# A change to a kernel

A Trainium2 kernel in raw Bass for eight cores. Each change is traced through the code before it is run; then its result is given, and at the end why.

## The inputs

From the reference program:

~~~python
kernel_name = 'mk_seq_postln_d1_jaxref_1024_b865d0'
~~~

The reference program's inputs, by name, type and shape, before any split over the cores:

~~~text
L0_attn_hidden_states: float32 [8, 4096, 1024]
L0_attn_W_qkv: float32 [2048, 1024]
L0_attn_conv_w: float32 [2048, 1, 4]
L0_attn_W_z: float32 [1024, 1024]
L0_attn_W_b: float32 [16, 1024]
L0_attn_W_a: float32 [16, 1024]
L0_attn_dt_bias: float32 [16]
L0_attn_A_log: float32 [16]
L0_attn_norm_weight: float32 [64]
L0_attn_W_out: float32 [1024, 1024]
L0_ffn_w_gate: float32 [4096, 1024]
L0_ffn_w_up: float32 [4096, 1024]
L0_ffn_w_down: float32 [1024, 4096]
~~~

## The kernel

This version passes the check below. Parts that the changes do not touch are left out, as marked.

~~~python
import numpy as np
from contextlib import ExitStack
import concourse.bass as bass
import concourse.mybir as mybir
# ... lines 5 to 11 stand in the diff
D = 1024
NH = 16
NJ = 8
DK = 64
DV = 64
CONV = 2048
INNER = 4096
C = 128
# ... lines 20 to 25 stand in the diff
    NCH = NGR * CPG
    NTT = seq_len // 128
    nc = bass.Bass("TRN2", target_bir_lowering=False)
    x_d = nc.dram_tensor("x", [seq_len, D], F32, kind="ExternalInput").ap()
    wqkv_d = nc.dram_tensor("wqkv", [CONV, D], F32, kind="ExternalInput").ap()
    convw_d = nc.dram_tensor("convw", [CONV, 4], F32, kind="ExternalInput").ap()
    wz_d = nc.dram_tensor("wz", [D, D], F32, kind="ExternalInput").ap()
    wba_d = nc.dram_tensor("wba", [32, D], F32, kind="ExternalInput").ap()
# ... lines 34 to 36 left out
    wout_d = nc.dram_tensor("wout", [D, D], F32, kind="ExternalInput").ap()
    wg_d = nc.dram_tensor("wg", [INNER, D], F32, kind="ExternalInput").ap()
    wu_d = nc.dram_tensor("wu", [INNER, D], F32, kind="ExternalInput").ap()
    wd_d = nc.dram_tensor("wd", [D, INNER], F32, kind="ExternalInput").ap()
    out_d = nc.dram_tensor("out", [seq_len, D], F32, kind="ExternalOutput").ap()
    x1_d = nc.dram_tensor("x1s", [seq_len, D], F32, kind="Internal").ap()
    wdt_d = nc.dram_tensor("wdts", [INNER, D], BF16, kind="Internal").ap()
    bc_d = nc.dram_tensor("bcast", [1, 4096], F32, kind="Internal").ap()
    bc2_d = nc.dram_tensor("bcast2", [1, 64], F32, kind="Internal").ap()
    es = ExitStack()
    def sem(name):
        return es.enter_context(nc.semaphore(name))
    def sbt(name, shape, dt):
        return es.enter_context(nc.sbuf_tensor(name, shape, dt))
    def pst(name, shape, dt):
        return es.enter_context(nc.psum_tensor(name, shape, dt))
# ... lines 53 to 120 left out
    s_om = sem("out_mm")
    s_ov = sem("out_v")
    s_n1 = sem("v_ln_stat")
# ... lines 124 to 163 stand in the diff
    mask_incl = sbt("mask_incl", [128, 128], F32)
    mask_str = sbt("mask_str", [128, 128], F32)
# ... lines 166 to 168 left out
    onecol = sbt("onecol", [128, 1], F32)
    eps5c = sbt("eps5c", [128, 1], F32)
    eps6c = sbt("eps6c", [128, 1], F32)
    cstat = sbt("cstat", [128, 16], F32)
    pbig = pst("pbig", [128, 2048], F32)
    psolA = pst("psolA", [128, 512], F32)
    psolB = pst("psolB", [128, 512], F32)
    psolC = pst("psolC", [128, 512], F32)
    pmisc = pst("pmisc", [128, 512], F32)
    pbbf = pbig[:].bitcast(BF16)
    esA = ExitStack()
    def sA(name, shape, dt):
        return esA.enter_context(nc.sbuf_tensor(name, shape, dt))
# ... lines 182 to 230 left out
    x1t = otm
    esA.close()
# ... lines 233 to 256 stand in the diff
        return qkvs[p0:p0 + 64, oc * 528 + 16 + c0: oc * 528 + 16 + c1]
    def ksl(j, c0, c1):
        oc = 4 + j // 2
        p0 = (j % 2) * 64
        return qkvs[p0:p0 + 64, oc * 528 + 16 + c0: oc * 528 + 16 + c1]
# ... lines 262 to 270 left out
        return pw[:, (2 * i) * 128:(2 * i + 1) * 128]
    def pwo(i):
# ... lines 273 to 287 stand in the diff
        e.dma_start(out=nw_rep[:], in_=nw_d.partition_broadcast(128).squeeze(1)).then_inc(s_ld0, 16)
        n = 0
        for (O, dst, stride) in ((CONV, wqkvT, CONV), (32, wbaT, 32), (D, wzT, D), (D, woutT, D)):
            for r in range(max(1, O // 128)):
# ... lines 292 to 296 left out
                src, w = (stgba, 32) if O == 32 else (stg, 128)
                for ic in range(8):
                    e.dma_start(out=dst[:, ic * stride + r * 128: ic * stride + r * 128 + w],
                                in_=src[:, ic * 128:(ic + 1) * 128], transpose=True).then_inc(s_wt, 16)
            if O == 32:
                for oc in range(16):
                    e.dma_start(out=convw_sb[:, oc * 4:(oc + 1) * 4],
                                in_=convw_d[oc * 128:(oc + 1) * 128, :]).then_inc(s_cw, 16)
# ... lines 305 to 317 left out
    def sync_p1(e, ci):
# ... lines 319 to 323 left out
        e.dma_start(out=bc2_d[0:1, 0:16], in_=Gtm[127:128, :]).then_inc(s_bcW, 16)
        e.wait_ge(s_bcW, 48 * (ci + 1))
        e.wait_ge(s_lam8, ci)
        e.dma_start(out=GCrep[:], in_=bc2_d[0:1, 0:16].partition_broadcast(128).squeeze(1)).then_inc(s_bcG, 16)
    def sync_rep(e, ci, k):
        off = (k // 2) * 2048 + (k % 2) * 1024
        e.wait_ge(s_et, 4 * ci + k)
        e.dma_start(out=repG[:], in_=bc_d[0:1, off:off + 1024].partition_broadcast(128).squeeze(1)).then_inc(s_rg, 16)
# ... lines 332 to 345 left out
    def sync_hn(e, ci):
        tt = ci % CPG
        e.wait_ge(s_om, 2 * ci)
        e.wait_ge(s_og5, ci + 1)
        for ic in range(8):
# ... lines 351 to 353 left out
    def sync_x1(e, ci):
        e.wait_ge(s_n3, ci + 1)
        e.dma_start(out=x1_d[ci * 128:(ci + 1) * 128, :], in_=x1t[:]).then_inc(s_x1s, 16)
# ... lines 357 to 372 left out
                sync_hn(e, ci)
                sync_x1(e, ci)
# ... lines 375 to 410 stand in the diff
        e.affine_select(out=identB[:], in_=identB[:], compare_op=ALU.not_equal, fill=1.0, base=0,
                        pattern=[[-1, 128]], channel_multiplier=1).then_inc(s_gc, 1)
# ... lines 413 to 426 left out
        e.affine_select(out=mask_str[:], in_=mask_str[:], compare_op=ALU.is_gt, fill=NEG, base=0,
# ... lines 428 to 443 left out
    def pool_phase1(e):
        for g in range(NGR):
            t0 = g * GT
            e.wait_ge(s_hnf, 128 * CPG * g)
# ... lines 448 to 482 stand in the diff
            e.wait_ge(s_wt, 128 * 33)
            e.wait_ge(s_vset, 1)
        e.wait_ge(s_apv, 12 * 4 * g)
        for oc in range(16):
            ps = pbig[:, (oc % 4) * 512:((oc % 4) + 1) * 512]
            n = 32 * g + oc
            if n >= 4:
                e.wait_ge(s_qe, n - 3)
            for ic in range(8):
                r = e.matmul(ps, lhsT=wqkvT[:, ic * CONV + oc * 128: ic * CONV + (oc + 1) * 128],
                             rhs=xfm[:, ic * GT:(ic + 1) * GT], start=(ic == 0), stop=(ic == 7))
            r.then_inc(s_qm, 1)
        for oc in range(16):
            ps = pbig[:, (oc % 4) * 512:((oc % 4) + 1) * 512]
            n = 32 * g + 16 + oc
# ... lines 498 to 525 left out
    def pe_p0(e, ci):
# ... lines 527 to 531 left out
        e.transpose(pbig[0:16, 1664:1792], in_=glb[:, tt * 32 + 16:(tt + 1) * 32],
                    identity=identF[:]).then_inc(s_gT, 1)
# ... lines 534 to 579 left out
    def pe_wave(e, ci, w):
# ... lines 581 to 602 left out
        for i, h in enumerate(hs):
            slot = (h // 4) * 2 + (h % 2)
# ... lines 605 to 620 left out
    def pe_out(e, ci):
        e.wait_ge(s_hnf, 128 * (ci + 1))
        e.wait_ge(s_wo, 2 * ci + 2)
        for oc2 in range(2):
# ... lines 625 to 629 left out
            r.then_inc(s_om, 1)
    def pe_phase1(e):
        e.wait_ge(s_gc, 10)
        for g in range(NGR):
# ... lines 634 to 640 left out
            for tt in range(CPG):
# ... lines 642 to 651 left out
                if nx:
                    pe_solve(e, ci + 1, 0)
# ... lines 654 to 726 stand in the diff
        e.memset(eps6c[:], 1e-6)
        e.wait_ge(s_nega, 1)
        e.tensor_scalar(out=negexpA[:], in0=negexpA[:], scalar1=-1.0, scalar2=None,
                        op0=ALU.mult).then_inc(s_nega2, 1)
        e.wait_ge(s_cw, 256)
        e.wait_ge(s_gc, 10)
        for oc in range(16):
            for j in range(4):
                col = (oc * 4 + j) * 128
                e.tensor_scalar(out=diag[:, col:col + 128], in0=identB[:],
                                scalar1=convw_sb[:, oc * 4 + j:oc * 4 + j + 1], scalar2=None, op0=ALU.mult)
# ... lines 738 to 745 left out
    def v_group(e, g):
        for oc in range(16):
            e.wait_ge(s_qm, 32 * g + 16 + oc + 1)
            e.tensor_copy(out=qkvs[:, oc * 528 + 13: oc * 528 + 16],
                          in_=qkvs[:, oc * 528 + 16 + 509: oc * 528 + 16 + 512]).then_inc(s_halo, 1)
        for tt in range(4):
# ... lines 752 to 756 left out
            e.tensor_add(out=sp_t[:], in0=pmisc[:, 16:32], in1=dtb_rep[:]).then_inc(s_ba1, 1)
# ... lines 758 to 764 left out
            e.tensor_scalar(out=lcol, in0=lcol, scalar1=-1.0, scalar2=None, op0=ALU.mult).then_inc(s_ba5, 1)
    def v_p0(e, ci):
# ... lines 767 to 776 left out
        e.tensor_copy(out=Gtm[:], in_=pbig[0:128, 1792:1808]).then_inc(s_gtm, 1)
# ... lines 778 to 841 left out
    def v_wave(e, ci, w):
# ... lines 843 to 871 left out
        for i, h in enumerate(odd):
            slot = (h // 4) * 2 + (h % 2)
            r = e.tensor_copy(out=Sb2[:, slot * DV:(slot + 1) * DV], in_=pmisc[0:128, i * 64:(i + 1) * 64])
        r.then_inc(s_wsb2, 1)
    def v_gate(e, ci):
# ... lines 877 to 882 left out
        e.tensor_reduce(out=sp_t[:], in_=pscr[:].rearrange("p (h d) -> p h d", h=16),
                        axis=AX.X, op=ALU.add).then_inc(s_og3, 1)
# ... lines 885 to 903 left out
    def v_ln(e, ci):
# ... lines 905 to 919 left out
        e.tensor_scalar(out=x1t[:], in0=x1t[:], scalar1=cstat[:, 2:3], scalar2=cstat[:, 6:7],
                        op0=ALU.subtract, op1=ALU.mult).then_inc(s_n3, 1)
    def v_phase1(e):
        v_setup(e)
        for g in range(NGR):
# ... lines 925 to 935 left out
            for tt in range(CPG):
# ... lines 937 to 956 left out
                v_ln(e, ci)
                if nx:
# ... lines 959 to 1127 stand in the diff
        e.wait_ge(s_vset, 1)
        e.wait_ge(s_nega2, 1)
    def s_group(e, g):
        for oc in range(16):
            ps = pbig[:, (oc % 4) * 512:((oc % 4) + 1) * 512]
            e.wait_ge(s_qm, 32 * g + oc + 1)
            if oc == 0:
                e.wait_ge(s_wmm, 2 * 4 * g)
                e.wait_ge(s_ktv, 192 * 4 * g)
            e.activation(out=qkvs[:, oc * 528 + 16: oc * 528 + 16 + GT], in_=ps, func=AF.Identity).then_inc(s_qe, 1)
        for oc in range(16):
            ps = pbig[:, (oc % 4) * 512:((oc % 4) + 1) * 512]
            e.wait_ge(s_qm, 32 * g + 16 + oc + 1)
            e.wait_ge(s_halo, 16 * g + oc + 1)
            e.activation(out=qkvs[:, oc * 528 + 16: oc * 528 + 16 + GT], in_=ps, func=AF.Silu).then_inc(s_qe, 1)
        e.wait_ge(s_og, 4 * g)
        for tt in range(4):
            for zc in range(2):
                ps = psolA[:] if zc == 0 else psolB[:]
                e.wait_ge(s_zm, 8 * g + 2 * tt + zc + 1)
                e.activation(out=zs[:, tt * 1024 + zc * 512: tt * 1024 + (zc + 1) * 512], in_=ps,
                             func=AF.Silu).then_inc(s_ze, 1)
        for tt in range(4):
# ... lines 1151 to 1171 left out
            e.activation(out=sp_t2[:], in_=pmisc[:, 0:16], func=AF.Relu, scale=-1.0).then_inc(s_ba4, 1)
            e.wait_ge(s_ba5, n + 1)
            e.activation(out=btm[:, tt * 16:(tt + 1) * 16], in_=lcol, func=AF.Exp).then_inc(s_ba6, 1)
# ... lines 1175 to 1185 left out
    def s_eh(e, ci, k):
# ... lines 1187 to 1189 left out
        if k < 2:
            if ci >= 2:
                e.wait_ge(s_wu, 2 * (ci - 1))
            dst = par2(Einc, ci, 2048)
        else:
            e.wait_ge(s_sq, 12 * ci)
            dst = Ebs
        e.activation(out=dst[:, h0 * 128:(h0 + 8) * 128], in_=etmp[:], func=AF.Exp).then_inc(s_ex, 1)
    def s_p7(e, ci):
# ... lines 1199 to 1202 left out
        for h in range(NH):
            o = (h // 2) * 128 + (h % 2) * 64
            e.activation(out=xhead(ci, h)[:, 0:64], in_=vtm[:, o:o + 64], func=AF.Identity,
                         scale=btm[:, tt * 16 + h:tt * 16 + h + 1])
# ... lines 1207 to 1215 left out
    def s_wave(e, ci, w):
# ... lines 1217 to 1220 left out
        for i, h in enumerate(hs):
            r = e.activation(out=kbh[:, i * 64:(i + 1) * 64], in_=kslc(ci, h), func=AF.Identity,
                             scale=par2(EGc, ci, NH)[:, h:h + 1])
# ... lines 1224 to 1236 left out
    def s_gate(e, ci):
# ... lines 1238 to 1244 left out
        e.activation(out=sp_t2[:], in_=sp_t2[:], func=AF.Exp, scale=-0.5).then_inc(s_og4, 1)
    def s_ln(e, ci):
# ... lines 1247 to 1249 left out
        e.activation(out=cstat[:, 6:7], in_=cstat[:, 6:7], func=AF.Exp, scale=-0.5).then_inc(s_n2, 1)
    def s_phase1(e):
        s_setup(e)
        for g in range(NGR):
# ... lines 1254 to 1261 left out
            for tt in range(CPG):
# ... lines 1263 to 1276 left out
                    s_solve(e, ci + 1, 0)
                s_ln(e, ci)
# ... lines 1279 to 1312 stand in the diff
            def _(e):
                sync_phase1(e)
                sync_ffn_weights(e)
                sync_ffn(e)
            @blk.gpsimd
# ... lines 1318 to 1324 stand in the diff
                v_phase1(e)
                v_ffn_weights(e)
# ... lines 1327 to 1368 left out
~~~

## The check

Each version is built for the chip and then run in the instruction-level simulator with its race detector on. The run must end, and the outputs must be finite and agree with the reference within bounds. A version can fail by a data race, a semaphore race, a deadlock, NaN or inf, wrong values, a read of memory that it has not written, or a refusal by the build. The simulator fills memory that was never written with NaN and refuses most reads of bytes that still belong to an earlier tile.

## Change 1, to the kernel above

~~~diff
--- before.py
+++ after.py
@@ -5,7 +5,7 @@
 from concourse.bass_utils import run_bass_kernel_spmd
 F32 = mybir.dt.float32
 BF16 = mybir.dt.bfloat16
-I32 = mybir.dt.int32
+F8 = mybir.dt.float8e4
 AF = mybir.ActivationFunctionType
 ALU = mybir.AluOpType
 AX = mybir.AxisListType
@@ -20,6 +20,7 @@
 GT = 512
 LN8 = float(np.log(8.0))
 NEG = -1e30
+MAGIC = 12582912.0
 def build_nc(seq_len=4096):
     NGR = seq_len // GT
     CPG = GT // C
@@ -124,40 +125,37 @@
     s_n2 = sem("s_ln_rs")
     s_n3 = sem("v_ln_out")
     s_x1s = sem("x1_stored")
-    s_vB = sem("v_sgs0")
-    s_amq = [sem("am_ld0"), sem("am_ld1")]
+    s_amq = [sem("am_ld0"), sem("am_ld1"), sem("am_ld2")]
     s_ams = sem("am_abs")
-    s_amv = sem("am_acc")
+    s_amv = sem("am_rowsum")
     s_amt = sem("am_total_mm")
-    s_amc = sem("am_total_v")
-    s_amw = sem("am_total_st")
-    s_aml = sem("am_total_ld")
     s_srep = sem("v_srep")
-    s_twq = [sem("tw_ld0"), sem("tw_ld1")]
+    s_twq = [sem("tw_ld0"), sem("tw_ld1"), sem("tw_ld2")]
+    s_twa = sem("tw_low")
     s_tw = sem("tw_tern")
     s_twm = sem("tw_transposed")
     s_twc = sem("tw_copied")
-    s_tdq = sem("td_ld")
-    s_td = sem("td_tern")
-    s_tdm = sem("td_transposed")
-    s_tdc = sem("td_copied")
-    s_tds = sem("td_stored")
-    s_wd = [sem("wd_ld0"), sem("wd_ld1"), sem("wd_ld2")]
-    s_x1 = [sem("x1_ld0"), sem("x1_ld1")]
+    s_x1 = [sem("x1_ld0"), sem("x1_ld1"), sem("x1_ld2")]
+    s_xqy = sem("v_xq_scaled")
     s_xq = sem("v_xq")
     s_xqm = sem("xq_transposed")
-    s_xqf = sem("v_xqfm")
-    s_gu = sem("gu_mm")
+    s_xqf = sem("xq_copied")
+    s_g = sem("gate_mm")
+    s_u = sem("up_mm")
     s_sil = sem("s_silu")
     s_h = sem("v_h")
+    s_hmx = sem("v_hmax")
+    s_sc = sem("v_hscale")
+    s_ya = sem("s_hq_scaled")
     s_hq = sem("v_hq")
     s_hqm = sem("hq_transposed")
-    s_hqf = sem("v_hqfm")
+    s_hqf = sem("hq_copied")
     s_dn = sem("down_mm")
-    s_pv = sem("v_post")
-    s_ps = sem("s_post")
+    s_pr = sem("v_resid")
+    s_pv = sem("v_stats")
+    s_ps = sem("p_rstd")
     s_po = sem("v_out")
-    s_o = sem("out_stored")
+    s_o = [sem("out_stored0"), sem("out_stored1")]
     identB = sbt("identB", [128, 128], BF16)
     ishB = sbt("ishB", [128, 128], BF16)
     identF = sbt("identF", [128, 128], F32)
@@ -233,24 +231,36 @@
     esB = ExitStack()
     def sB(name, shape, dt):
         return esB.enter_context(nc.sbuf_tensor(name, shape, dt))
-    wgT = sB("wgT", [128, 8 * INNER], BF16)
-    wuT = sB("wuT", [128, 8 * INNER], BF16)
-    wdk = sB("wdk", [128, 3 * 2048], BF16)
-    tfh = sB("tfh", [128, 1024], F32)
-    x1g = sB("x1g", [128, 2 * 1024], F32)
+    wg8 = sB("wg8", [128, 8 * INNER], F8)
+    wu8 = sB("wu8", [128, 8 * INNER], F8)
+    wd8 = sB("wd8", [128, 32 * D], F8)
+    sgs = sB("sgs", [128, 32], F32)
+    srep = sB("srep", [128, 16], F32)
+    ones = sB("ones", [128, 128], F32)
+    esW = ExitStack()
+    def sW(name, shape, dt):
+        return esW.enter_context(nc.sbuf_tensor(name, shape, dt))
+    wst = [sW("wst%d" % i, [128, 4096], F32) for i in range(3)]
+    wlo = sW("wlo", [128, 4096], BF16)
+    wtn = [sW("wtn%d" % i, [128, 4096], BF16) for i in range(2)]
+    esW.close()
+    x1g = [sB("x1g%d" % i, [128, 1024], F32) for i in range(3)]
+    xqy = sB("xqy", [128, 1024], F32)
     xq = sB("xq", [128, 1024], BF16)
     xqfm = sB("xqfm", [128, 2 * 1024], BF16)
+    sil = sB("sil", [128, 2 * 512], F32)
     h2 = sB("h2", [128, 4096], F32)
-    hqfm = sB("hqfm", [128, 2 * 4096], BF16)
-    sgs = sB("sgs", [128, 8], F32)
-    srep = sB("srep", [128, 8], F32)
-    scl = sB("scl", [128, 24], F32)
-    ot2 = sB("ot2", [128, 1024], F32)
-    tscr = sB("tscr", [128, 4096], BF16)
-    hq = tscr
+    hmx = sB("hmx", [128, 8], F32)
+    hq = sB("hq", [128, 4096], BF16)
+    hqfm = sB("hqfm", [128, 4096], BF16)
+    xsc = sB("xsc", [128, 8], F32)
+    hsc = sB("hsc", [128, 8], F32)
+    ot = [sB("ot%d" % i, [128, 1024], F32) for i in range(2)]
+    bst = sB("bst", [128, 12], F32)
+    lnv = sB("lnv", [128, 8], F32)
+    mgc = sB("mgc", [128, 1], F32)
+    mhalf = sB("mhalf", [128, 1], F32)
     esB.close()
-    hqf32 = hqfm[:].bitcast(F32)[:, 0:4096]
-    wstage = [h2[:], hqf32]
     def qsl(j, c0, c1):
         oc = j // 2
         p0 = (j % 2) * 64
@@ -273,15 +283,19 @@
         return pw[:, (2 * i + 1) * 128:(2 * i + 2) * 128]
     def hcol(buf, h):
         return buf[:, h * 128:(h + 1) * 128]
-    AM = ([(wg_d, 0)] * 8) + ([(wu_d, 1)] * 8) + ([(wd_d.rearrange("a (n b) -> (a n) b", b=1024), 2)] * 8)
-    def am_src(n):
-        wv = AM[n][0]
+    def w_src(n):
         r = n % 8
-        return wv[r * 512:(r + 1) * 512, :].rearrange("(a p) b -> p a b", p=128)
-    def tw_src(n):
-        wv = wg_d if n < 8 else wu_d
+        if n < 16:
+            wv = wg_d if n < 8 else wu_d
+            return wv[r * 512:(r + 1) * 512, :].rearrange("(a p) b -> p a b", p=128)
+        return wd_d[r * 128:(r + 1) * 128, :].rearrange("p (a b) -> p a b", a=4)
+    def w_dst(n, q):
         r = n % 8
-        return wv[r * 512:(r + 1) * 512, :].rearrange("(a p) b -> p a b", p=128)
+        if n < 16:
+            wv = wg8 if n < 8 else wu8
+            row = (r * 4 + q) * 128
+            return wv[:].rearrange("p (i o) -> p i o", i=8)[:, :, row:row + 128]
+        return wd8[:].rearrange("p (k o) -> p k o", k=32)[:, 8 * q:8 * q + 8, r * 128:(r + 1) * 128]
     def sync_weights(e):
         e.dma_start(out=dtb_rep[:], in_=dtb_d.partition_broadcast(128).squeeze(1)).then_inc(s_ld0, 16)
         e.dma_start(out=negexpA[:], in_=alog_d.partition_broadcast(128).squeeze(1)).then_inc(s_ld0, 16)
@@ -375,36 +389,28 @@
     def sync_ffn_weights(e):
         e.wait_ge(s_x1s, 16 * NCH)
         e.wait_ge(s_om, 2 * NCH)
-        for n in range(0, 24, 2):
-            e.wait_ge(s_ams, max(0, n - 1))
-            e.dma_start(out=h2[:].rearrange("p (a b) -> p a b", a=4), in_=am_src(n)).then_inc(s_amq[0], 16)
-        e.wait_ge(s_amc, 1)
-        e.dma_start(out=bc2_d[0:1, 32:35], in_=sgs[0:1, 4:7]).then_inc(s_amw, 16)
-        e.wait_ge(s_amw, 16)
-        e.dma_start(out=srep[:, 0:3], in_=bc2_d[0:1, 32:35].partition_broadcast(128).squeeze(1)).then_inc(s_aml, 16)
-        e.wait_ge(s_ams, 24)
-        for n in range(0, 16, 2):
-            e.wait_ge(s_tw, max(0, n - 1))
-            e.dma_start(out=h2[:].rearrange("p (a b) -> p a b", a=4), in_=tw_src(n)).then_inc(s_twq[0], 16)
-        e.wait_ge(s_tw, 16)
-        for r in range(8):
-            e.wait_ge(s_td, r)
-            e.dma_start(out=h2[:], in_=wd_d[r * 128:(r + 1) * 128, :]).then_inc(s_tdq, 16)
-            e.wait_ge(s_tdc, r + 1)
-            e.dma_start(out=wdt_d[:, r * 128:(r + 1) * 128].rearrange("(a p) b -> p a b", p=128),
-                        in_=hqfm[:, 0:4096].rearrange("p (a b) -> p a b", a=32)).then_inc(s_tds, 16)
+        for n in range(24):
+            if n >= 3:
+                e.wait_ge(s_ams, n - 2)
+            e.dma_start(out=wst[n % 3][:].rearrange("p (a b) -> p a b", a=4), in_=w_src(n)).then_inc(s_amq[n % 3], 16)
+        for n in range(24):
+            e.wait_ge(s_ams, 22 + min(2, n))
+            if n >= 3:
+                e.wait_ge(s_tw, n - 2)
+            e.dma_start(out=wst[n % 3][:].rearrange("p (a b) -> p a b", a=4), in_=w_src(n)).then_inc(s_twq[n % 3], 16)
     def sync_ffn(e):
-        for ti in range(NTT + 1):
-            if ti < NTT:
-                if ti >= 2:
-                    e.wait_ge(s_po, ti - 1)
-                e.dma_start(out=x1g[:, (ti % 2) * 1024:(ti % 2) * 1024 + 1024],
-                            in_=x1_d[ti * 128:(ti + 1) * 128, :]).then_inc(s_x1[ti % 2], 16)
-            if ti >= 1:
-                pi = ti - 1
-                e.wait_ge(s_po, pi + 1)
-                e.dma_start(out=out_d[pi * 128:(pi + 1) * 128, :], in_=ot2[:]).then_inc(s_o, 16)
-        e.wait_ge(s_o, 16 * NTT)
+        e.wait_ge(s_twm, 96)
+        for t in range(NTT + 2):
+            if t < NTT:
+                if t >= 3:
+                    e.wait_ge(s_pr, t - 2)
+                e.dma_start(out=x1g[t % 3][:], in_=x1_d[t * 128:(t + 1) * 128, :]).then_inc(s_x1[t % 3], 16)
+            if t >= 2:
+                p = t - 2
+                e.wait_ge(s_po, p + 1)
+                e.dma_start(out=out_d[p * 128:(p + 1) * 128, :], in_=ot[p % 2][:]).then_inc(s_o[p % 2], 16)
+        e.wait_ge(s_o[0], 16 * (NTT // 2))
+        e.wait_ge(s_o[1], 16 * (NTT // 2))
     def pool_setup(e):
         e.memset(identB[:], 0.0).then_inc(s_gc, 1)
         e.wait_ge(s_gc, 1)
@@ -448,35 +454,11 @@
             for tt in range(4):
                 e.dma_start(out=xbst[:, tt * 1024:(tt + 1) * 1024],
                             in_=x_d[t0 + tt * 128: t0 + (tt + 1) * 128, :]).then_inc(s_xb, 16)
-    def pool_ffn_weights(e):
-        e.wait_ge(s_x1s, 16 * NCH)
-        e.wait_ge(s_om, 2 * NCH)
-        for n in range(1, 24, 2):
-            e.wait_ge(s_ams, max(0, n - 1))
-            e.dma_start(out=hqf32.rearrange("p (a b) -> p a b", a=4), in_=am_src(n)).then_inc(s_amq[1], 16)
-        e.wait_ge(s_ams, 24)
-        for n in range(1, 16, 2):
-            e.wait_ge(s_tw, max(0, n - 1))
-            e.dma_start(out=hqf32.rearrange("p (a b) -> p a b", a=4), in_=tw_src(n)).then_inc(s_twq[1], 16)
-    def pool_wd(e, grp):
-        par = (grp % 3) * 2048
-        e.dma_start(out=wdk[:, par:par + 2048].rearrange("p (a b) -> p a b", a=2),
-                    in_=wdt_d[grp * 256:(grp + 1) * 256, :].rearrange("(a p) b -> p a b", p=128)
-                    ).then_inc(s_wd[grp % 3], 16)
     def pool_ffn(e):
-        e.wait_ge(s_tds, 128)
-        e.wait_ge(s_twm, 16)
-        for pi in range(NTT):
-            e.wait_ge(s_dn, 16 * pi)
-            for grp in range(3):
-                pool_wd(e, grp)
-            for grp in range(13):
-                e.wait_ge(s_dn, 16 * pi + grp + 1)
-                pool_wd(e, grp + 3)
-    def wd_loaded(pi, grp):
-        slot = grp % 3
-        per = (6, 5, 5)[slot]
-        return 16 * (pi * per + grp // 3 + 1)
+        for p in range(NTT):
+            e.wait_ge(s_pv, p + 1)
+            e.tensor_tensor(out=lnv[:, 4 + p % 2:5 + p % 2], in0=lnv[:, 2 + p % 2:3 + p % 2], in1=mhalf[:],
+                            op=ALU.pow).then_inc(s_ps, 1)
     def pe_group(e, g):
         e.wait_ge(s_xf, 512 * (g + 1))
         if g == 0:
@@ -654,73 +636,86 @@
                     pe_solve(e, ci + 1, 1)
     def pe_ffn_weights(e):
         e.wait_ge(s_x1s, 16 * NCH)
-        e.wait_ge(s_amv, 24)
-        e.matmul(pmisc[0:1, 0:3], lhsT=onecol[:], rhs=sgs[:, 0:3], start=True, stop=True).then_inc(s_amt, 1)
-        for n in range(16):
+        e.wait_ge(s_amv, 1)
+        e.matmul(pmisc[:, 0:3], lhsT=ones[:], rhs=sgs[:, 24:27], start=True, stop=True).then_inc(s_amt, 1)
+        e.wait_ge(s_srep, 1)
+        for n in range(24):
             e.wait_ge(s_tw, n + 1)
-            e.wait_ge(s_twc, n)
-            for s_ in range(32):
-                r = e.transpose(pbbf[:, s_ * 128:(s_ + 1) * 128], in_=tscr[:, s_ * 128:(s_ + 1) * 128],
-                                identity=identB[:])
-            r.then_inc(s_twm, 1)
-        for n in range(8):
-            e.wait_ge(s_td, n + 1)
-            e.wait_ge(s_twc, 16)
-            e.wait_ge(s_tdc, n)
-            for kk in range(32):
-                r = e.transpose(pbbf[:, kk * 128:(kk + 1) * 128], in_=tscr[:, kk * 128:(kk + 1) * 128],
-                                identity=identB[:])
-            r.then_inc(s_tdm, 1)
-        e.wait_ge(s_tdc, 8)
-    def pe_down(e, pi):
-        e.wait_ge(s_hqf, pi + 1)
-        e.wait_ge(s_po, pi)
-        for grp in range(16):
-            par = (grp % 3) * 2048
-            e.wait_ge(s_wd[grp % 3], wd_loaded(pi, grp))
-            for a in range(2):
-                kk = grp * 2 + a
-                for oc in range(2):
-                    r = e.matmul(psolA[:] if oc == 0 else psolB[:],
-                                 lhsT=hqfm[:, (pi % 2) * 4096 + kk * 128:(pi % 2) * 4096 + (kk + 1) * 128],
-                                 rhs=wdk[:, par + a * 1024 + oc * 512: par + a * 1024 + (oc + 1) * 512],
-                                 start=(kk == 0), stop=(kk == 31))
-            r.then_inc(s_dn, 1)
+            for q in range(4):
+                f = 4 * n + q
+                if f >= 4:
+                    e.wait_ge(s_twc, f - 3)
+                for i in range(8):
+                    r = e.transpose(pbbf[:, q * 1024 + i * 128: q * 1024 + (i + 1) * 128],
+                                    in_=wtn[n % 2][:, q * 1024 + i * 128: q * 1024 + (i + 1) * 128],
+                                    identity=identB[:])
+                r.then_inc(s_twm, 1)
+    TB = [psolC[:].bitcast(BF16), pmisc[:].bitcast(BF16)]
+    def pe_xt(e, t):
+        e.wait_ge(s_xq, t + 1)
+        if t >= 1:
+            e.wait_ge(s_hqf, 4 * (t - 1))
+        for ic in range(8):
+            r = e.transpose(TB[0][:, ic * 128:(ic + 1) * 128], in_=xq[:, ic * 128:(ic + 1) * 128], identity=identB[:])
+        r.then_inc(s_xqm, 1)
+    def pe_ht(e, t, q):
+        e.wait_ge(s_hq, 4 * t + q + 1)
+        if q >= 2:
+            e.wait_ge(s_hqf, 4 * t + q - 1)
+        elif q == 0:
+            e.wait_ge(s_xqf, min(t + 2, NTT))
+        else:
+            e.wait_ge(s_hqf, 4 * t)
+        for i in range(8):
+            kk = 8 * q + i
+            r = e.transpose(TB[q % 2][:, i * 128:(i + 1) * 128], in_=hq[:, kk * 128:(kk + 1) * 128],
+                            identity=identB[:])
+        r.then_inc(s_hqm, 1)
+    def pe_gu(e, t, cc):
+        n = 8 * t + cc
+        xb = (t % 2) * 1024
+        psg = pbig[:, ((2 * cc) % 4) * 512:(((2 * cc) % 4) + 1) * 512]
+        psu = pbig[:, ((2 * cc + 1) % 4) * 512:(((2 * cc + 1) % 4) + 1) * 512]
+        if n >= 2:
+            e.wait_ge(s_sil, n - 1)
+        for ic in range(8):
+            r = e.matmul(psg, lhsT=xqfm[:, xb + ic * 128: xb + (ic + 1) * 128],
+                         rhs=wg8[:, ic * INNER + cc * 512: ic * INNER + (cc + 1) * 512],
+                         start=(ic == 0), stop=(ic == 7))
+        r.then_inc(s_g, 1)
+        if n >= 2:
+            e.wait_ge(s_h, n - 1)
+        for ic in range(8):
+            r = e.matmul(psu, lhsT=xqfm[:, xb + ic * 128: xb + (ic + 1) * 128],
+                         rhs=wu8[:, ic * INNER + cc * 512: ic * INNER + (cc + 1) * 512],
+                         start=(ic == 0), stop=(ic == 7))
+        r.then_inc(s_u, 1)
+    def pe_down(e, t):
+        e.wait_ge(s_pr, t)
+        for kk in range(32):
+            if kk % 8 == 0:
+                e.wait_ge(s_hqf, 4 * t + kk // 8 + 1)
+            for oc in range(2):
+                r = e.matmul(psolA[:] if oc == 0 else psolB[:], lhsT=hqfm[:, kk * 128:(kk + 1) * 128],
+                             rhs=wd8[:, kk * 1024 + oc * 512: kk * 1024 + (oc + 1) * 512],
+                             start=(kk == 0), stop=(kk == 31))
+        r.then_inc(s_dn, 1)
     def pe_ffn(e):
-        for ti in range(NTT + 1):
-            if ti >= 1:
-                pe_down(e, ti - 1)
-            if ti < NTT:
-                xb = (ti % 2) * 1024
-                e.wait_ge(s_xq, ti + 1)
-                e.wait_ge(s_xqf, ti)
-                for ic in range(8):
-                    r = e.transpose(psolC[:].bitcast(BF16)[:, ic * 128:(ic + 1) * 128],
-                                    in_=xq[:, ic * 128:(ic + 1) * 128], identity=identB[:])
-                r.then_inc(s_xqm, 1)
-                e.wait_ge(s_xqf, ti + 1)
-                for cc in range(8):
-                    psg = pbig[:, ((2 * cc) % 4) * 512:(((2 * cc) % 4) + 1) * 512]
-                    psu = pbig[:, ((2 * cc + 1) % 4) * 512:(((2 * cc + 1) % 4) + 1) * 512]
-                    if cc >= 2:
-                        e.wait_ge(s_h, 8 * ti + cc - 1)
-                    elif ti >= 1:
-                        e.wait_ge(s_hqf, ti)
-                    for ic in range(8):
-                        e.matmul(psg, lhsT=xqfm[:, xb + ic * 128: xb + (ic + 1) * 128],
-                                 rhs=wgT[:, ic * INNER + cc * 512: ic * INNER + (cc + 1) * 512],
-                                 start=(ic == 0), stop=(ic == 7))
-                    for ic in range(8):
-                        r = e.matmul(psu, lhsT=xqfm[:, xb + ic * 128: xb + (ic + 1) * 128],
-                                     rhs=wuT[:, ic * INNER + cc * 512: ic * INNER + (cc + 1) * 512],
-                                     start=(ic == 0), stop=(ic == 7))
-                    r.then_inc(s_gu, 1)
-                e.wait_ge(s_hq, ti + 1)
-                e.wait_ge(s_h, 8 * ti + 8)
-                for kk in range(32):
-                    r = e.transpose(pbbf[:, kk * 128:(kk + 1) * 128], in_=hq[:, kk * 128:(kk + 1) * 128],
-                                    identity=identB[:])
-                r.then_inc(s_hqm, 1)
+        e.wait_ge(s_twc, 96)
+        pe_xt(e, 0)
+        for t in range(NTT):
+            e.wait_ge(s_xqf, t + 1)
+            for cc in range(8):
+                pe_gu(e, t, cc)
+                if t >= 1 and cc < 4:
+                    pe_ht(e, t - 1, cc)
+                if t + 1 < NTT and cc == 5:
+                    pe_xt(e, t + 1)
+            if t >= 1:
+                pe_down(e, t - 1)
+        for q in range(4):
+            pe_ht(e, NTT - 1, q)
+        pe_down(e, NTT - 1)
     def v_setup(e):
         e.memset(onecol[:], 1.0)
         e.memset(eps5c[:], 1e-5)
@@ -959,169 +954,118 @@
                     v_solve(e, ci + 1, 1)
     def v_ffn_weights(e):
         e.wait_ge(s_x1s, 16 * NCH)
-        e.memset(sgs[:], 0.0).then_inc(s_vB, 1)
+        e.memset(ones[:], 1.0)
+        e.memset(mgc[:], MAGIC)
+        e.memset(mhalf[:], -0.5)
+        e.wait_ge(s_ams, 24)
+        e.tensor_reduce(out=sgs[:, 24:27], in_=sgs[:, 0:24].rearrange("p (w n) -> p w n", w=3),
+                        axis=AX.X, op=ALU.add).then_inc(s_amv, 1)
+        e.wait_ge(s_amt, 1)
+        e.tensor_scalar(out=srep[:, 0:3], in0=pmisc[:, 0:3], scalar1=1.0 / (INNER * D), scalar2=1e-5,
+                        op0=ALU.mult, op1=ALU.max)
+        e.drain()
+        e.tensor_scalar(out=srep[:, 3:6], in0=srep[:, 0:3], scalar1=0.5, scalar2=None, op0=ALU.mult)
+        e.tensor_scalar(out=srep[:, 6:9], in0=srep[:, 0:3], scalar1=-0.5, scalar2=None,
+                        op0=ALU.mult).then_inc(s_srep, 1)
+        e.wait_ge(s_srep, 1)
         for n in range(24):
-            col = AM[n][1]
-            e.wait_ge(s_ams, n + 1)
-            if n > 0:
-                e.wait_ge(s_amv, n)
-            e.tensor_add(out=sgs[:, col:col + 1], in0=sgs[:, col:col + 1],
-                         in1=sgs[:, 3 + n % 2:4 + n % 2]).then_inc(s_amv, 1)
-        e.wait_ge(s_amt, 1)
-        e.tensor_copy(out=sgs[0:1, 4:7], in_=pmisc[0:1, 0:3]).then_inc(s_amc, 1)
-        e.wait_ge(s_aml, 16)
-        e.tensor_scalar(out=srep[:, 0:3], in0=srep[:, 0:3], scalar1=1.0 / (INNER * D), scalar2=1e-5,
-                        op0=ALU.mult, op1=ALU.max)
-        e.drain()
-        e.reciprocal(out=srep[:, 3:6], in_=srep[:, 0:3]).then_inc(s_srep, 1)
-        e.wait_ge(s_srep, 1)
-        for n in range(16):
-            dst, sc = (wgT, 3) if n < 8 else (wuT, 4)
-            src = wstage[n % 2]
-            r4 = n % 8
-            e.wait_ge(s_twq[n % 2], 16 * (n // 2 + 1))
-            e.wait_ge(s_twm, n)
-            e.tensor_scalar(out=tscr[:], in0=src, scalar1=srep[:, sc:sc + 1], scalar2=0.5,
-                            op0=ALU.mult, op1=ALU.is_gt)
-            e.tensor_scalar(out=wdk[:, 0:4096], in0=src, scalar1=srep[:, sc:sc + 1], scalar2=-0.5,
-                            op0=ALU.mult, op1=ALU.is_lt)
-            e.drain()
-            e.tensor_sub(out=tscr[:], in0=tscr[:], in1=wdk[:, 0:4096]).then_inc(s_tw, 1)
-            e.wait_ge(s_twm, n + 1)
-            for a in range(4):
-                for ic in range(8):
-                    o = ic * INNER + (r4 * 4 + a) * 128
-                    r = e.tensor_copy(out=dst[:, o:o + 128], in_=pbbf[:, (a * 8 + ic) * 128:(a * 8 + ic + 1) * 128])
-            r.then_inc(s_twc, 1)
-        for n in range(8):
-            e.wait_ge(s_tdq, 16 * (n + 1))
-            e.wait_ge(s_tdm, n)
-            e.tensor_scalar(out=tscr[:], in0=h2[:], scalar1=srep[:, 5:6], scalar2=0.5, op0=ALU.mult, op1=ALU.is_gt)
-            e.tensor_scalar(out=hqfm[:, 4096:8192], in0=h2[:], scalar1=srep[:, 5:6], scalar2=-0.5,
-                            op0=ALU.mult, op1=ALU.is_lt)
-            e.drain()
-            e.tensor_sub(out=tscr[:], in0=tscr[:], in1=hqfm[:, 4096:8192]).then_inc(s_td, 1)
-            e.wait_ge(s_tdm, n + 1)
-            e.wait_ge(s_tds, 16 * n)
-            for kk in range(32):
-                r = e.tensor_copy(out=hqfm[:, kk * 128:(kk + 1) * 128], in_=pbbf[:, kk * 128:(kk + 1) * 128])
-            r.then_inc(s_tdc, 1)
-        e.wait_ge(s_tds, 128)
-    def v_xquant(e, ti):
-        scb = 12 * (ti % 2)
-        xsl = x1g[:, (ti % 2) * 1024:(ti % 2) * 1024 + 1024]
-        tq1 = hqfm[:].bitcast(I32)[:, (ti % 2) * 2048:(ti % 2) * 2048 + 2048]
-        e.wait_ge(s_x1[ti % 2], 16 * (ti // 2 + 1))
-        e.wait_ge(s_xqm, ti)
-        if ti >= 2:
-            e.wait_ge(s_dn, 16 * (ti - 1))
-        e.drain()
-        e.tensor_reduce(out=scl[:, scb:scb + 1], in_=xsl, axis=AX.X, op=ALU.max, apply_absolute_value=True)
-        e.drain()
-        e.tensor_scalar(out=scl[:, scb:scb + 1], in0=scl[:, scb:scb + 1], scalar1=1e-5, scalar2=None, op0=ALU.max)
-        e.drain()
-        e.reciprocal(out=scl[:, scb + 1:scb + 2], in_=scl[:, scb:scb + 1])
-        e.drain()
-        e.tensor_scalar(out=scl[:, scb + 1:scb + 2], in0=scl[:, scb + 1:scb + 2], scalar1=127.0, scalar2=None,
-                        op0=ALU.mult)
-        e.tensor_scalar(out=scl[:, scb + 2:scb + 3], in0=scl[:, scb:scb + 1], scalar1=1.0 / 127.0, scalar2=None,
-                        op0=ALU.mult)
-        e.drain()
-        e.tensor_mul(out=scl[:, scb + 3:scb + 4], in0=scl[:, scb + 2:scb + 3], in1=srep[:, 0:1])
-        e.tensor_mul(out=scl[:, scb + 4:scb + 5], in0=scl[:, scb + 2:scb + 3], in1=srep[:, 1:2])
-        e.drain()
-        e.tensor_scalar(out=tq1[:, 0:1024], in0=xsl, scalar1=scl[:, scb + 1:scb + 2], scalar2=512.5,
-                        op0=ALU.mult, op1=ALU.add)
-        e.drain()
-        e.scalar_tensor_tensor(out=tfh[:], in0=xsl, scalar=scl[:, scb + 1:scb + 2], in1=tq1[:, 0:1024],
-                               op0=ALU.mult, op1=ALU.subtract)
-        e.drain()
-        e.tensor_scalar(out=tfh[:], in0=tfh[:], scalar1=-512.5, scalar2=-1.0, op0=ALU.is_lt, op1=ALU.mult)
-        e.drain()
-        e.scalar_tensor_tensor(out=xq[:], in0=tfh[:], scalar=-512.0, in1=tq1[:, 0:1024],
-                               op0=ALU.add, op1=ALU.add).then_inc(s_xq, 1)
-    def v_mid(e, ti):
-        scb = 12 * (ti % 2)
-        tq1 = hqfm[:].bitcast(I32)[:, (ti % 2) * 2048:(ti % 2) * 2048 + 2048]
-        e.wait_ge(s_xqm, ti + 1)
-        for ic in range(8):
-            r = e.tensor_copy(out=xqfm[:, (ti % 2) * 1024 + ic * 128:(ti % 2) * 1024 + (ic + 1) * 128],
-                              in_=psolC[:].bitcast(BF16)[:, ic * 128:(ic + 1) * 128])
-        r.then_inc(s_xqf, 1)
-        for cc in range(8):
-            psu = pbig[:, ((2 * cc + 1) % 4) * 512:(((2 * cc + 1) % 4) + 1) * 512]
-            e.wait_ge(s_sil, 8 * ti + cc + 1)
-            e.scalar_tensor_tensor(out=h2[:, cc * 512:(cc + 1) * 512], in0=psu, scalar=scl[:, scb + 4:scb + 5],
-                                   in1=ot2[:, (cc % 2) * 512:(cc % 2) * 512 + 512],
-                                   op0=ALU.mult, op1=ALU.mult).then_inc(s_h, 1)
-        e.wait_ge(s_hqm, ti)
-        e.drain()
-        e.tensor_reduce(out=scl[:, scb + 5:scb + 6], in_=h2[:], axis=AX.X, op=ALU.max, apply_absolute_value=True)
-        e.drain()
-        e.tensor_scalar(out=scl[:, scb + 5:scb + 6], in0=scl[:, scb + 5:scb + 6], scalar1=1e-5, scalar2=None,
-                        op0=ALU.max)
-        e.drain()
-        e.reciprocal(out=scl[:, scb + 6:scb + 7], in_=scl[:, scb + 5:scb + 6])
-        e.drain()
-        e.tensor_scalar(out=scl[:, scb + 6:scb + 7], in0=scl[:, scb + 6:scb + 7], scalar1=127.0, scalar2=None,
-                        op0=ALU.mult)
-        for w2 in range(4):
-            hsl = h2[:, w2 * 1024:(w2 + 1) * 1024]
-            e.drain()
-            e.tensor_scalar(out=tq1[:, 0:1024], in0=hsl, scalar1=scl[:, scb + 6:scb + 7], scalar2=512.5,
-                            op0=ALU.mult, op1=ALU.add)
-            e.drain()
-            e.scalar_tensor_tensor(out=tfh[:], in0=hsl, scalar=scl[:, scb + 6:scb + 7], in1=tq1[:, 0:1024],
-                                   op0=ALU.mult, op1=ALU.subtract)
-            e.drain()
-            e.tensor_scalar(out=tfh[:], in0=tfh[:], scalar1=-512.5, scalar2=-1.0, op0=ALU.is_lt, op1=ALU.mult)
-            e.drain()
-            r = e.scalar_tensor_tensor(out=hq[:, w2 * 1024:(w2 + 1) * 1024], in0=tfh[:], scalar=-512.0,
-                                       in1=tq1[:, 0:1024], op0=ALU.add, op1=ALU.add)
-        r.then_inc(s_hq, 1)
-        e.drain()
-        e.scalar_tensor_tensor(out=scl[:, scb + 7:scb + 8], in0=scl[:, scb + 5:scb + 6], scalar=1.0 / 127.0,
-                               in1=srep[:, 2:3], op0=ALU.mult, op1=ALU.mult)
-        e.wait_ge(s_hqm, ti + 1)
-        for kk in range(32):
-            r = e.tensor_copy(out=hqfm[:, (ti % 2) * 4096 + kk * 128:(ti % 2) * 4096 + (kk + 1) * 128],
-                              in_=pbbf[:, kk * 128:(kk + 1) * 128])
-        r.then_inc(s_hqf, 1)
-    def v_post(e, pi):
-        scb = 12 * (pi % 2)
-        pxb = (pi % 2) * 1024
-        e.wait_ge(s_dn, 16 * (pi + 1))
-        e.drain()
-        e.wait_ge(s_o, 16 * pi)
-        e.scalar_tensor_tensor(out=ot2[:, 0:512], in0=psolA[:], scalar=scl[:, scb + 7:scb + 8],
-                               in1=x1g[:, pxb: pxb + 512], op0=ALU.mult, op1=ALU.add)
-        e.scalar_tensor_tensor(out=ot2[:, 512:1024], in0=psolB[:], scalar=scl[:, scb + 7:scb + 8],
-                               in1=x1g[:, pxb + 512: pxb + 1024], op0=ALU.mult, op1=ALU.add)
-        e.drain()
-        e.scalar_tensor_tensor(out=h2[:, 0:1024], in0=ot2[:], scalar=1.0, in1=ot2[:], op0=ALU.mult, op1=ALU.mult)
-        e.drain()
-        e.tensor_reduce(out=scl[:, scb + 8:scb + 9], in_=ot2[:], axis=AX.X, op=ALU.add)
-        e.tensor_reduce(out=scl[:, scb + 9:scb + 10], in_=h2[:, 0:1024], axis=AX.X, op=ALU.add)
-        e.drain()
-        e.tensor_scalar(out=scl[:, scb + 8:scb + 9], in0=scl[:, scb + 8:scb + 9], scalar1=1.0 / D, scalar2=None,
-                        op0=ALU.mult)
-        e.tensor_scalar(out=scl[:, scb + 9:scb + 10], in0=scl[:, scb + 9:scb + 10], scalar1=1.0 / D, scalar2=None,
-                        op0=ALU.mult)
-        e.drain()
-        e.tensor_mul(out=scl[:, scb + 10:scb + 11], in0=scl[:, scb + 8:scb + 9], in1=scl[:, scb + 8:scb + 9])
-        e.drain()
-        e.tensor_sub(out=scl[:, scb + 9:scb + 10], in0=scl[:, scb + 9:scb + 10],
-                     in1=scl[:, scb + 10:scb + 11]).then_inc(s_pv, 1)
-        e.wait_ge(s_ps, pi + 1)
-        e.tensor_scalar(out=ot2[:], in0=ot2[:], scalar1=scl[:, scb + 8:scb + 9], scalar2=scl[:, scb + 11:scb + 12],
+            m = n // 8
+            e.wait_ge(s_twq[n % 3], 16 * (n // 3 + 1))
+            e.wait_ge(s_tw, n)
+            e.tensor_scalar(out=wlo[:], in0=wst[n % 3][:], scalar1=srep[:, 6 + m:7 + m], scalar2=None,
+                            op0=ALU.is_lt).then_inc(s_twa, 1)
+            e.wait_ge(s_twa, n + 1)
+            if n >= 2:
+                e.wait_ge(s_twm, 4 * (n - 1))
+            e.scalar_tensor_tensor(out=wtn[n % 2][:], in0=wst[n % 3][:], scalar=srep[:, 3 + m:4 + m], in1=wlo[:],
+                                   op0=ALU.is_gt, op1=ALU.subtract).then_inc(s_tw, 1)
+    def v_xquant(e, t):
+        src = x1g[t % 3]
+        e.wait_ge(s_x1[t % 3], 16 * (t // 3 + 1))
+        if t >= 2:
+            e.wait_ge(s_sil, 8 * (t - 1))
+        e.drain()
+        e.tensor_reduce(out=xsc[:, 0:1], in_=src[:], axis=AX.X, op=ALU.max, apply_absolute_value=True)
+        e.drain()
+        e.tensor_scalar(out=xsc[:, 1:2], in0=xsc[:, 0:1], scalar1=1e-5, scalar2=1.0 / 127.0, op0=ALU.max, op1=ALU.mult)
+        e.drain()
+        e.reciprocal(out=xsc[:, 2:3], in_=xsc[:, 1:2])
+        e.tensor_mul(out=xsc[:, 4 + 2 * (t % 2):5 + 2 * (t % 2)], in0=xsc[:, 1:2], in1=srep[:, 0:1])
+        e.tensor_mul(out=xsc[:, 5 + 2 * (t % 2):6 + 2 * (t % 2)], in0=xsc[:, 1:2], in1=srep[:, 1:2])
+        e.drain()
+        e.tensor_scalar(out=xqy[:], in0=src[:], scalar1=xsc[:, 2:3], scalar2=MAGIC, op0=ALU.mult,
+                        op1=ALU.add).then_inc(s_xqy, 1)
+        e.wait_ge(s_xqy, t + 1)
+        e.wait_ge(s_xqm, t)
+        e.tensor_scalar(out=xq[:], in0=xqy[:], scalar1=-MAGIC, scalar2=None, op0=ALU.add).then_inc(s_xq, 1)
+    def v_h(e, t, cc):
+        n = 8 * t + cc
+        psu = pbig[:, ((2 * cc + 1) % 4) * 512:(((2 * cc + 1) % 4) + 1) * 512]
+        e.wait_ge(s_u, n + 1)
+        e.wait_ge(s_sil, n + 1)
+        if t >= 1 and cc == 0:
+            e.wait_ge(s_hq, 4 * t)
+        e.scalar_tensor_tensor(out=h2[:, cc * 512:(cc + 1) * 512], in0=psu,
+                               scalar=xsc[:, 5 + 2 * (t % 2):6 + 2 * (t % 2)],
+                               in1=sil[:, (cc % 2) * 512:(cc % 2) * 512 + 512],
+                               op0=ALU.mult, op1=ALU.mult).then_inc(s_h, 1)
+        e.wait_ge(s_h, n + 1)
+        e.tensor_reduce(out=hmx[:, cc:cc + 1], in_=h2[:, cc * 512:(cc + 1) * 512], axis=AX.X, op=ALU.max,
+                        apply_absolute_value=True).then_inc(s_hmx, 1)
+    def v_hquant(e, t):
+        e.wait_ge(s_hmx, 8 * t + 8)
+        e.tensor_reduce(out=hsc[:, 0:1], in_=hmx[:], axis=AX.X, op=ALU.max)
+        e.drain()
+        e.tensor_scalar(out=hsc[:, 1:2], in0=hsc[:, 0:1], scalar1=1e-5, scalar2=1.0 / 127.0, op0=ALU.max, op1=ALU.mult)
+        e.drain()
+        e.reciprocal(out=hsc[:, 2:3], in_=hsc[:, 1:2]).then_inc(s_sc, 1)
+        e.tensor_mul(out=hsc[:, 4 + t % 2:5 + t % 2], in0=hsc[:, 1:2], in1=srep[:, 2:3])
+        if t >= 1:
+            e.wait_ge(s_hqm, 4 * t)
+        for q in range(4):
+            e.wait_ge(s_ya, 4 * t + q + 1)
+            e.tensor_scalar(out=hq[:, q * 1024:(q + 1) * 1024], in0=h2[:, q * 1024:(q + 1) * 1024],
+                            scalar1=-MAGIC, scalar2=None, op0=ALU.add).then_inc(s_hq, 1)
+    def v_post(e, p):
+        o = ot[p % 2]
+        e.wait_ge(s_dn, p + 1)
+        if p >= 2:
+            e.wait_ge(s_o[p % 2], 16 * (p // 2))
+            e.wait_ge(s_po, p - 1)
+        e.scalar_tensor_tensor(out=o[:, 0:512], in0=psolA[:], scalar=hsc[:, 4 + p % 2:5 + p % 2],
+                               in1=x1g[p % 3][:, 0:512], op0=ALU.mult, op1=ALU.add)
+        e.scalar_tensor_tensor(out=o[:, 512:1024], in0=psolB[:], scalar=hsc[:, 4 + p % 2:5 + p % 2],
+                               in1=x1g[p % 3][:, 512:1024], op0=ALU.mult, op1=ALU.add).then_inc(s_pr, 1)
+        e.wait_ge(s_pr, p + 1)
+        e.bn_stats(out=bst[:, 0:6], in_=o[:, 0:512])
+        e.bn_stats(out=bst[:, 6:12], in_=o[:, 512:1024])
+        e.drain()
+        e.bn_aggr(out=lnv[:, 0:2], in_=bst[:])
+        e.drain()
+        e.tensor_copy(out=lnv[:, 6 + p % 2:7 + p % 2], in_=lnv[:, 0:1])
+        e.tensor_scalar(out=lnv[:, 2 + p % 2:3 + p % 2], in0=lnv[:, 1:2], scalar1=1e-5, scalar2=None,
+                        op0=ALU.add).then_inc(s_pv, 1)
+    def v_norm(e, p):
+        o = ot[p % 2]
+        e.wait_ge(s_ps, p + 1)
+        e.tensor_scalar(out=o[:], in0=o[:], scalar1=lnv[:, 6 + p % 2:7 + p % 2], scalar2=lnv[:, 4 + p % 2:5 + p % 2],
                         op0=ALU.subtract, op1=ALU.mult).then_inc(s_po, 1)
     def v_ffn(e):
-        for ti in range(NTT + 1):
-            if ti < NTT:
-                v_xquant(e, ti)
-                v_mid(e, ti)
-            if ti >= 1:
-                v_post(e, ti - 1)
+        e.wait_ge(s_twm, 96)
+        v_xquant(e, 0)
+        for t in range(NTT):
+            for cc in range(8):
+                v_h(e, t, cc)
+                if cc == 1 and t >= 2:
+                    v_norm(e, t - 2)
+                if cc == 3 and t + 1 < NTT:
+                    v_xquant(e, t + 1)
+            v_hquant(e, t)
+            if t >= 1:
+                v_post(e, t - 1)
+        v_norm(e, NTT - 2)
+        v_post(e, NTT - 1)
+        v_norm(e, NTT - 1)
     def s_setup(e):
         e.wait_ge(s_ld0, 48)
         e.activation(out=negexpA[:], in_=negexpA[:], func=AF.Exp).then_inc(s_nega, 1)
@@ -1279,34 +1223,43 @@
                 if nx:
                     s_solve(e, ci + 1, 1)
     def s_ffn_weights(e):
-        e.wait_ge(s_vB, 1)
+        e.wait_ge(s_x1s, 16 * NCH)
         for n in range(24):
-            e.wait_ge(s_amq[n % 2], 16 * (n // 2 + 1))
-            if n >= 2:
-                e.wait_ge(s_amv, n - 1)
+            e.wait_ge(s_amq[n % 3], 16 * (n // 3 + 1))
             e.wait_ge(s_ams, n)
-            e.activation(out=tscr[:], in_=wstage[n % 2], func=AF.Abs,
-                         accum_out=sgs[:, 3 + n % 2:4 + n % 2]).then_inc(s_ams, 1)
+            e.activation(out=wtn[0][:], in_=wst[n % 3][:], func=AF.Abs, accum_out=sgs[:, n:n + 1]).then_inc(s_ams, 1)
+        for n in range(24):
+            for q in range(4):
+                e.wait_ge(s_twm, 4 * n + q + 1)
+                e.activation(out=w_dst(n, q), in_=pbbf[:, q * 1024:(q + 1) * 1024].rearrange("p (i o) -> p i o", i=8),
+                             func=AF.Copy, saturate=False).then_inc(s_twc, 1)
+    def a_xt(e, t):
+        e.wait_ge(s_xqm, t + 1)
+        e.activation(out=xqfm[:, (t % 2) * 1024:(t % 2) * 1024 + 1024], in_=TB[0], func=AF.Copy).then_inc(s_xqf, 1)
+    def a_ht(e, t, q):
+        e.wait_ge(s_hqm, 4 * t + q + 1)
+        e.activation(out=hqfm[:, q * 1024:(q + 1) * 1024], in_=TB[q % 2], func=AF.Copy).then_inc(s_hqf, 1)
     def s_ffn(e):
-        for ti in range(NTT + 1):
-            if ti < NTT:
-                scb = 12 * (ti % 2)
-                e.wait_ge(s_o, 16 * max(0, ti - 1))
-                for cc in range(8):
-                    psg = pbig[:, ((2 * cc) % 4) * 512:(((2 * cc) % 4) + 1) * 512]
-                    e.wait_ge(s_gu, 8 * ti + cc + 1)
-                    if 8 * ti + cc >= 2:
-                        e.wait_ge(s_h, 8 * ti + cc - 1)
-                    e.activation(out=ot2[:, (cc % 2) * 512:(cc % 2) * 512 + 512], in_=psg, func=AF.Silu,
-                                 scale=scl[:, scb + 3:scb + 4]).then_inc(s_sil, 1)
-            if ti >= 1:
-                pscb = 12 * ((ti - 1) % 2)
-                e.wait_ge(s_pv, ti)
-                e.activation(out=scl[:, pscb + 11:pscb + 12], in_=scl[:, pscb + 9:pscb + 10], func=AF.Ln,
-                             bias=eps5c[:, 0:1])
-                e.drain()
-                e.activation(out=scl[:, pscb + 11:pscb + 12], in_=scl[:, pscb + 11:pscb + 12], func=AF.Exp,
-                             scale=-0.5).then_inc(s_ps, 1)
+        a_xt(e, 0)
+        for t in range(NTT):
+            for cc in range(8):
+                n = 8 * t + cc
+                psg = pbig[:, ((2 * cc) % 4) * 512:(((2 * cc) % 4) + 1) * 512]
+                e.wait_ge(s_g, n + 1)
+                if n >= 2:
+                    e.wait_ge(s_h, n - 1)
+                e.activation(out=sil[:, (cc % 2) * 512:(cc % 2) * 512 + 512], in_=psg, func=AF.Silu,
+                             scale=xsc[:, 4 + 2 * (t % 2):5 + 2 * (t % 2)]).then_inc(s_sil, 1)
+                if t >= 1 and cc < 4:
+                    a_ht(e, t - 1, cc)
+                if t + 1 < NTT and cc == 5:
+                    a_xt(e, t + 1)
+            e.wait_ge(s_sc, t + 1)
+            for q in range(4):
+                e.activation(out=h2[:, q * 1024:(q + 1) * 1024], in_=h2[:, q * 1024:(q + 1) * 1024], func=AF.Identity,
+                             scale=hsc[:, 2:3], bias=mgc[:, 0:1]).then_inc(s_ya, 1)
+        for q in range(4):
+            a_ht(e, NTT - 1, q)
     with es:
         with nc.Block() as blk:
             @blk.sync
@@ -1318,7 +1271,6 @@
             def _(e):
                 pool_setup(e)
                 pool_phase1(e)
-                pool_ffn_weights(e)
                 pool_ffn(e)
             @blk.vector
             def _(e):
~~~

### Trace

1. Hunks in order.
- Header: `I32` becomes `F8`; `MAGIC` is added.
- Semaphores: am/tw/x1 become triples; `s_td*`, `s_wd` and others go; `s_g`, `s_u`, `s_hmx`, `s_sc`, `s_ya`, `s_pr`, `s_twa` and others arrive.
- Buffers: fp8 weights `wg8`, `wu8`, `wd8`; a nested `esW` holds `wst`, `wlo`, `wtn` and closes before `x1g ... mhalf` are allocated.
- Helpers: `w_src`, `w_dst`.
- SP: 24 loads for the means, 24 for ternarising, then x1 loads and output stores.
- Pool: DMA work removed; a `pow` per tile added.
- PE: 96 blocks of eight transposes; new FFN order.
- DVE: ternarising, quantising, residual, norm rewritten.
- ACT: abs sums, fp8 copies, Silu, `h2` scaling with `bias=mgc`.
- Block: `pool_ffn_weights` call removed.

2. Space. The fp8 weights take 3*32768 = 98304 bytes per partition, the `esW` set 3*16384+8192+2*8192 = 73728, and the set after it about 67.8 KB in the same place. The old `wgT` and `wuT` alone took 131072, and the old total was about 207 KB against about 173 KB now. Space shrinks.

3. Abs loop. SP loads n into `wst[n % 3]` after `s_ams` reaches n-2, so the reader of n-3 is finished. n=0,1,2 go unguarded except by `s_x1s` and `s_om`; n=23 waits 21. ACT waits `s_amq[n % 3]` for 16*(n//3+1): n=0 gives 16, n=11 gives 64, n=23 gives 128. One load per semaphore is in flight. Each sum has its own `sgs` column, and the scratch `wtn[0]` is ordered by `e.wait_ge(s_ams, n)`. Closed.

4. Mean. DVE reduces 24 columns to 24:27 after `s_ams` 24, PE multiplies with `ones`, and DVE scales `pmisc`. `ones` is set on DVE before the reduce that raises `s_amv`, one wait earlier. All 128 partitions get the total, which replaces the DRAM broadcast. `srep[:, 3:9]` holds plus and minus half the clamped mean; a drain separates the dependent ops. Closed by `e.wait_ge(s_srep, 1)`.

5. Ternarising. Second-pass loads wait `22 + min(2, n)`: n=0 needs 22, which covers n=21, the last user of `wst[0]`; n=2 needs 24. From n=3, `s_tw` n-2 frees the slot. `wlo` is rewritten after `s_tw` n, `wtn[n % 2]` after `s_twm` 4(n-1), which covers n-2. PE writes bank q for f=4n+q after `s_twc` f-3, so f-4 has been copied out. The bf16 transposes use even, dense runs, as the Trainium skill's PSUM page demands for their paired writes. ACT puts values -1, 0, 1 into fp8, exact there. For n=16, q=1, i=0 the destination is `wd8` k=8, columns 0:128, which is what `rhs=wd8[:, kk * 1024 + ...]` reads. Closed.

6. The aliased region: which later buffers hold data written before the staging ends? Offsets from the start of `esW`: `wst` 0-49152, `wlo` 49152-57344, `wtn[0]` 57344-65536, `wtn[1]` 65536-73728. After `esW.close()`, allocation restarts there: `x1g` 0-12288, `xqy` to 16384, `xq` to 18432, `xqfm` to 22528, `sil` to 26624, `h2` to 43008, `hmx` to 43040, `hq` to 51232, `hqfm` to 59424, `xsc` and `hsc` to 59488, `ot` to 67680, `bst` to 67728, `lnv` to 67760, `mgc` to 67764, `mhalf` to 67768. Padding of the small tensors moves the last two by at most some hundreds of bytes. Both lie inside `wtn[1]`. The two sets cannot stand side by side, as 98+74+68 KB exceeds the 208 KB usable.

7. Who writes `mgc` and `mhalf`? Only `e.memset(mgc[:], MAGIC)` and `e.memset(mhalf[:], -0.5)` at the head of `v_ffn_weights`. Then on DVE n=1, 3, ..., 23 each execute `e.scalar_tensor_tensor(out=wtn[n % 2][:], ...)` over all 4096 columns of `wtn[1]`. The last, n=23, leaves two bf16 ternary values in each of those words. Nothing printed in `v_ffn` sets them again. So both constants are gone before their first reader.

8. Effect. ACT computes `h2 = h2*scale + mgc` with `mgc` near 0 or near ±1 in place of 12582912. DVE then adds `-MAGIC`, so `hq` is about -1.26e7 everywhere instead of an integer within ±127. The down product becomes roughly a huge multiple of the column sums of `wd8`, and x1 is drowned. Pool raises the variance to about 0 or ±1 in place of -0.5. All these are finite in fp32: sums near 1e9 times small scales, a variance of perhaps 1e10, and at most its first power. No NaN arises by this route, since the variance plus 1e-5 is positive.

9. Is it rather a race or an unwritten read? The memset and the overwrite are both on DVE with `s_ams`, `s_amt` and `s_srep` waits between. The ACT read follows through `s_tw`, PE, `s_twm` and later `s_sc`; the Pool read follows through `s_pv`. Every access is ordered and the bytes are written, though through another name; these are raw Bass tensors and no pool tile is involved. The remaining alias users start after `e.wait_ge(s_twm, 96)` on SP and DVE, so those are clean.

10. FFN loop order. SP's load t+1 follows the store of t-2, which needs `s_po` t-1, raised by `v_norm` at cc=1 of trip t; DVE wants the load at cc=3. No cycle. `pe_xt(t+1)` at cc=5 waits `s_hqf` 4t, met by the copies at cc<4. The last trip, `pe_ht(NTT-1, 0)`, uses `min(t + 2, NTT)`, so it does not wait for a tile that never comes.

11. Other shared buffers. `sil` has two halves: ACT waits `s_h` n-1. `xsc` parity is guarded by `e.wait_ge(s_sil, 8 * (t - 1))`. `hsc[:, 2:3]` is rewritten only after all four `s_ya` of the former tile. psolA and psolB are reused after `e.wait_ge(s_pr, t)`; `x1g` after `s_pr` t-2. `ot` waits its own `s_o`. `lnv` parity is safe because Pool's value for p-2 was consumed by `v_norm` beforehand.

12. Operand legality. Pool `pow` touches SBUF only. The moving fp8 operand beside a bf16 stationary one is two narrow dtypes; the Trainium skill does not say that this pair is refused. `saturate=False` is a builder argument that cannot be judged from the page.

13. Weighing. The overwritten constants occur on every schedule and spoil every output row, with finite numbers. A build refusal over mixed dtypes, or a report that `mgc` holds another buffer's bytes, is a lesser possibility. The forecast is wrong values.

Verdict before the run: it gives wrong values (chance of passing: 5 in 100).

### Result

The version read memory that it had not written, or went out of bounds.

~~~text
RuntimeError: Attempt to read data for sbuf tensor mgc (id: 93) accessed memory that's potentially conflicting with
  - wtn1 (line 242, 
~~~

## Trying a fix

Step 7 found the fault. The message names `mgc` (id 93) as the tensor read; `wtn1`, line 242, is the staging tile over its bytes; the text ends there. `mhalf` has the same slip. Both memsets must follow the last staging use, which `e.wait_ge(s_twm, 96)` in `v_ffn` marks.

~~~diff
--- before.py
+++ after.py
@@ -956,6 +956,4 @@
         e.wait_ge(s_x1s, 16 * NCH)
         e.memset(ones[:], 1.0)
-        e.memset(mgc[:], MAGIC)
-        e.memset(mhalf[:], -0.5)
         e.wait_ge(s_ams, 24)
         e.tensor_reduce(out=sgs[:, 24:27], in_=sgs[:, 0:24].rearrange("p (w n) -> p w n", w=3),
@@ -1053,4 +1051,6 @@
     def v_ffn(e):
         e.wait_ge(s_twm, 96)
+        e.memset(mgc[:], MAGIC)
+        e.memset(mhalf[:], -0.5)
         v_xquant(e, 0)
         for t in range(NTT):
~~~

At `s_twm` 96 the tensor engine has read all of `wtn1`, and the vector engine writes it no more. Drains in `v_xquant` follow the memsets; ACT reads `mgc` after `s_sc`, Pool reads `mhalf` after `s_pv`. No count and no address changes. The remaining risk is a hidden second fault, such as the Pool `pow` or the rounding into `hq`, neither of which was certainly reached before the stop. Chance of passing: 85 in 100.

The patched version passed the check.

The run confirms that the constants now hold in the simulator, the Pool `pow` included; the patched version was not run on a chip. The patch cures the fault by making `mgc` and `mhalf` the last writers of their bytes. It adds no wait and gives up no part of the change. "Both memsets must follow the last staging use" is too strong: by the code, allocating both beside `ones`, before `esW` opens, would let the early memsets stand.

## Why change 1 failed

The check's stated rule decides: it "refuses most reads of bytes that still belong to an earlier tile", and it applies to tensors of raw Bass as well. Before the change no inner scope closed inside `esB`, so its tensors did not share bytes with one another, and constants such as `eps5c` lay outside it. By the code a chip would be harmed too: it would use ternary bit patterns as the rounding constant and as the exponent.

The trace in hindsight. Steps 6 and 7 found the overwritten constants; the verdict went wrong in step 9. It said "the bytes are written, though through another name; these are raw Bass tensors and no pool tile is involved", assuming that the ownership check covers pool tiles only. The read is refused before any output can be compared. Step 13 even listed this report, then ranked it below wrong values.

Step 8's picture of finite wrong outputs is what unchecked execution might give (not run). It takes the exponent to be near 0 or ±1 without reckoning the bit patterns: two bf16 values of ±1 make an fp32 near ±1, and a zero upper half makes a tiny one or zero, so the reading holds. The patched version passed with the rest of the change as it was, so steps 10 to 12 hid no second fault that this check finds.

To carry over. When a change closes a staging scope and allocates later tensors in its space, check for each of those tensors that its first write comes after the last read and the last write of the staging buffers whose bytes it takes; a constant set at the head of the staging function does not survive a later write to a staging buffer that covers it, and this simulator refuses its read.
